# A change to a kernel

A Trainium2 kernel in raw Bass. Each change is traced through the code before it is run; then its result is given, and at the end why.

## The inputs

The reference program's inputs, by name, type and shape:

~~~text
x: float32 [4, 256, 256]
fside_BxSxS_0: float32 [4, 256, 256]
cond_512: float32 [4, 64]
L0_cond_w: float32 [256]
L0_cond_u: float32 [256]
L0_attn_W: float32 [256, 256]
L0_attn_g1: float32 [16]
L0_attn_g2: float32 [16]
L0_attn_g3: float32 [16]
L0_cond2_w: float32 [256]
L0_cond2_u: float32 [256]
L0_ffn_weight: bfloat16 [256, 256]
L0_ffn_bias: bfloat16 [256]
L1_cond_w: float32 [256]
L1_cond_u: float32 [256]
L1_attn_w_q: float32 [256, 256]
L1_attn_w_k: float32 [256, 256]
L1_attn_w_v: float32 [256, 256]
L1_attn_w_o: float32 [256, 256]
L1_cond2_w: float32 [256]
L1_cond2_u: float32 [256]
L1_ffn_w1: float32 [1024, 256]
L1_ffn_w2: float32 [256, 1024]
~~~

## The kernel

This version passes the check below. Parts that the changes do not touch are left out, as marked.

~~~python
from contextlib import ExitStack
import numpy as np
import concourse.bass as bass
from concourse import mybir
ALU = mybir.AluOpType
ACT = mybir.ActivationFunctionType
AX = mybir.AxisListType.X
F32 = mybir.dt.float32
BF16 = mybir.dt.bfloat16
F16 = mybir.dt.float16
UP = 1024.0
FP8 = mybir.dt.float8e4
P = 128
B, T, C = 4, 256, 256
HALF = C // P
TT = T // P
SEG = HALF * T
N = B * SEG
H, D = 16, 16
SLOT = 32
CH = 4
PAIRS = H // 2
LAYERS = 4
HID = 4 * C
EXP30 = float(np.exp(np.float32(30.0)))
ROUND = 12582912.0
EPS_RMS = float(np.finfo(np.float32).eps)
EPS_Q8 = 1e-6
EPS_BIT = 1e-5
BLOCKED = -1e30
QSCALE = float(D) ** -0.5
LOADS = ["ld_k0", "ld_k1", "ld_k2", "ld_k3", "ld_x0", "ld_x1", "ld_x2", "ld_x3", "ld_vec", "ld_cond",
         "ld_ident", "ld_attn0p", "ld_gains", "ld_gcol", "ld_attn0", "ld_ffn0", "ld_attn1", "ld_rope", "ld_w1", "ld_w2"]
STEPS = [
# ... lines 35 to 46 left out
    "wabs_done", "wsum_done", "wscale_done", "wround_done", "wq_done", "tok_done", "x3_done", "xqb_done",
    "xqtr_done", "xqT_done", "po1_free", "g3tr_done", "g3_done", "hid_done", "relu_done", "rowscale_done", "sqr_done", "hq_done", "hqtr_done",
    "hqT_done", "ffn1_done", "res_done", "stored0", "stored1",
]
def build(nc, xT_d, kT_d, vec_d, cond_d, gains_d, gcol_d, attn0_d, attn0p_d, ffn0_d, bias0_d, attn1_d, w1_d, w2_d,
          ident_d, rope_d, out_d):
    ctx = ExitStack()
    with ctx:
        def sb(name, shape, dt=F32):
            return ctx.enter_context(nc.sbuf_tensor(name, shape, dt))
        S = {n: ctx.enter_context(nc.semaphore(n)) for n in LOADS + STEPS}
# ... lines 58 to 62 left out
        G = [sb(f"G{l}", [P, N]) for l in range(LAYERS)]
        RING = 3
        DT = [sb(f"DT{i}", [P, SEG + 8]) for i in range(2)]
# ... lines 66 to 98 left out
        WIDE = 3 * D
        kv = kpf[:, 0:2 * TT * H * WIDE].rearrange("p (n r s) -> p n r s", n=2, s=WIDE)
        TP = [sb(f"TP{i}", [P, CH, T]) for i in range(4)]
        E = sb("E", [P, 6, 2, 2 * T])
# ... lines 103 to 115 left out
        wsc = cond[:, 2, 16:24]
        fs = cond[:, 0:2, :].rearrange("p n (a b c) -> p (n a) b c", a=2, b=16)
        def f16(i, half):
            return TP[i][:].rearrange("p c t -> p (c t)").bitcast(F16)[:, half * CH * T:(half + 1) * CH * T] \
                .rearrange("p (c t) -> p c t", c=CH)
# ... lines 121 to 144 left out
        hrelu = [fwd[:, 1 + i].rearrange("p n c -> p (n c)") for i in range(2)]
        hsq = [ek[:, SEG:3 * SEG], mid[:, 1].rearrange("p n c -> p (n c)")]
        hqb = [kT[:, i * HID // 2:(i + 1) * HID // 2].bitcast(BF16) for i in range(2)]
        hqT = [kT[:, HID + i * HID // 2:HID + (i + 1) * HID // 2].bitcast(BF16) for i in range(2)]
        PS = ctx.enter_context(nc.psum_tensor("PS", [P, 4, 512], F32))
        PM = ctx.enter_context(nc.psum_tensor("PM", [P, 2, 512], F32))
        PO = ctx.enter_context(nc.psum_tensor("PO", [P, 2, 512], F32))
        def seg(b, lo=0, n=SEG):
            return slice(b * SEG + lo, b * SEG + lo + n)
        def wkv_at(n):
            return n // B, n % B, n % RING
        RAMP = 2
        BEFORE = 3 * B - 1
        FILL = (2, 2, 1, 2, 1, 2, 2, 1)
        PART_AT = {}
        for at in range(B * PAIRS):
            for _ in range(FILL[at % PAIRS]):
                n, part = divmod(len(PART_AT), 5)
                if n + RAMP < BEFORE:
                    PART_AT[n + RAMP, part] = at
        LATE = {BEFORE + 1: (0, 0, 2, 6, 8), BEFORE + 2: (3, 4, 6, 9, 11),
                BEFORE + 3: (7, 8, 10, 13, 14), BEFORE + 4: (11, 12, 14, 17, 18)}
        PREP = {1: 1, 2: PAIRS, 3: 2 * PAIRS}
        def parts(p):
            return [key for key, at in PART_AT.items() if at == p]
        def steps0(p, part, lag):
            return [n for n in range(RAMP, BEFORE) if PART_AT[n, part] + lag == p]
        def steps1(p, i, lag=0):
            return [n for n, at in LATE.items() if at[i] + lag == p]
        def prep(p, lag):
            return [b for b, at in PREP.items() if at + lag == p]
        def added(n):
            return 16 * len([m for m in range(1, n + 1) if m % 2 == n % 2])
        SLOTS0 = B * PAIRS + 7
        TILES = B * TT
        LEAD = 4
        HID_AT = (17, 19, 25, 27, 33, 34, 39, 40)
        SQUARE_AT = (17, 19, 25, 27, 34, 34, 39, 40)
        TURN_AT = (21, 23, 29, 31, 36, 37, 41, 42)
        DOWN_AT = (22, 24, 30, 32, 38, 40, 42, 43)
        PROJ_AT = (13, 21, 29, 35)
        ROWS_AT = (15, 23, 31, 37)
        X_AT = (16, 24, 32, 38)
        G3_AT = (12, 20, 28, 30)
        TURNY_AT = (11, 19, 27, 34)
        QK_AT = (-PAIRS, -PAIRS, 0, 1, 7, 8, 15, 16)
        ROT_AT = (-PAIRS, -PAIRS, 0, 1, 8, 9, 16, 17)
        SLOTS1 = range(-PAIRS, DOWN_AT[-1] + 1)
        def max_bank(n):
            return 0 if n == 1 else 2
        def hid_bank(t):
            return 0 if t >= TILES - 4 and t % 2 else 2
        def tiles(table, p):
            return [t for t, at in enumerate(table) if at == p]
        def again_at(p):
            q, odd = divmod(p + 2, 2)
            return [] if odd or not 0 <= q < B * CH else [divmod(q, CH)]
        def turny_at(p):
            return tiles(TURNY_AT, p)
        def downs(p):
            return len([t for t in range(4) if DOWN_AT[t] < p])
        PO1, DOWN_USES = {}, {}
        for p in SLOTS1:
            for b in turny_at(p):
                PO1["rows", b] = len(PO1)
            for key in again_at(p):
                PO1[("again",) + key] = len(PO1)
            for t in tiles(TURN_AT, p):
                PO1["hidden", t] = len(PO1)
            for b in tiles(X_AT, p):
                PO1["x", b] = len(PO1)
            for t in tiles(DOWN_AT, p):
                DOWN_USES[t] = len(PO1)
        block = ctx.enter_context(nc.Block())
# ... lines 219 to 248 left out
        def _(pool):
            count = [0]
            def link(ins):
                count[0] += 1
                ins.then_inc(S["pool_chain"], 1)
                pool.wait_ge(S["pool_chain"], count[0])
            def add_mid(n):
                r, o = n % RING, n % 2
                pool.wait_ge(S["mv_done"], n + 1)
                pool.wait_ge(S["scan_done"], 4 * n + 2)
                nc.gpsimd.dma_start(fwd[:, r], mid[:, o], accum_op=ALU.add).then_inc(S[f"mid_added{o}"], 16)
            def add_back(n):
                r, o = n % RING, n % 2
                pool.wait_ge(S[f"mid_added{o}"], added(n))
                pool.wait_ge(S["scan_done"], 4 * n + 4)
                nc.gpsimd.dma_start(fwd[:, r], bwd[:, o], accum_op=ALU.add).then_inc(S[f"back_added{o}"], 16)
            nc.gpsimd.memset(lnmin[:], 2.0 ** -60).then_inc(S["ln_bias"], 1)
            nc.gpsimd.memset(epsc[:], EPS_RMS).then_inc(S["pads_set"], 1)
# ... lines 267 to 269 left out
            pool.wait_ge(S["cond_tanh"], 1)
            nc.gpsimd.tensor_scalar(fb[:], cth[:], 0.05, 0.45, ALU.mult, ALU.add).then_inc(S["decay_ready"], 1)
            link(nc.gpsimd.tensor_scalar(dtf[:], cth[:], 0.25, 0.75, ALU.mult, ALU.add))
            pool.wait_ge(S["decay_exp"], 2)
            for l in range(LAYERS):
# ... lines 275 to 298 left out
            for p in SLOTS1:
                for b in range(1, B):
# ... lines 301 to 305 left out
                    for u in range(TT):
                        pool.wait_ge(S["rope_done"], TT * b + u + 1)
                        for n, rows in enumerate((kq, kk)):
                            dst = kp[:, b % 2, rows, :][:, u * H:(u + 1) * H, 0:D]
                            nc.gpsimd.tensor_tensor(dst, rot1[u][:, n * H:(n + 1) * H, :],
                                                    rot2[u][:, n * H:(n + 1) * H, :],
                                                    ALU.add).then_inc(S["qkp_done"], 1)
                for n in steps1(p, 1):
                    add_mid(n)
# ... lines 315 to 317 left out
        def _(act):
            nc.scalar.preload_act_table_set("exp_and_others")
            def tanh(s, b):
                if s == 0:
                    act.wait_ge(S[f"ld_x{b}"], 16)
                else:
                    act.wait_ge(S["x_done"], B * (s - 1) + b + 1)
                if s == 1:
                    act.wait_ge(S["proj0_done"], b + 1)
                if s == 2:
                    act.wait_ge(S["xq8_done"], b + 1)
                if s == 3:
                    act.wait_ge(S["vproj_done"], b + 1)
                nc.scalar.activation(sg[:, seg(b)], xT[:, seg(b)], ACT.Tanh, scale=0.5).then_inc(S["tanh_done"], 1)
            def prepare(n):
                l, b, r = wkv_at(n)
# ... lines 334 to 337 left out
                for h in range(HALF):
                    nc.scalar.activation(mid[:, n % 2, 0, h * T:(h + 1) * T], kT[:, seg(b, h * T, T)], ACT.Exp,
                                         bias=vec[:, 1, l, h:h + 1]).then_inc(S["prep_done"], 1)
                if n == 0:
                    act.wait_ge(S["decay_ready"], 1 + LAYERS)
                if n >= 2:
                    act.wait_ge(S["scan_done"], 4 * (n - 1))
                nc.scalar.activation(DT[n % 2][:, 0:SEG].rearrange("p (h t) -> p h t", t=T)[:, :, 1:T],
                                     dec[:, l, b, :, None].broadcast_to([P, HALF, T - 1]),
                                     ACT.Copy).then_inc(S["prep_done"], 1)
            def wkv(n):
                l, b, r = wkv_at(n)
                if n == 0:
                    act.wait_ge(S["den_early"], 1)
                else:
                    act.wait_ge(S[f"back_added{n % 2}"], added(n))
                nc.scalar.activation(fwd[:, r, 0], fwd[:, r, 0], ACT.Ln, bias=lnmin[:]).then_inc(S["ln_done"], 1)
                act.wait_ge(S["ln_done"], n + 1)
                nc.scalar.activation(fwd[:, r, 0], fwd[:, r, 0], ACT.Exp, scale=-1.0).then_inc(S["rec_done"], 1)
            for b in range(B):
                act.wait_ge(S[f"ld_k{b}"], 16)
                nc.scalar.activation(ek[:, seg(b)], kT[:, seg(b)], ACT.Exp).then_inc(S["ek_raw"], 1)
                if b == 0:
                    act.wait_ge(S["ld_vec"], 16)
                    nc.scalar.activation(ew[:], vec[:, 0], ACT.Exp).then_inc(S["decay_exp"], 1)
                    act.wait_ge(S["decay_exp"], 1)
                    nc.scalar.activation(dw[:], ew[:], ACT.Exp, scale=-1.0).then_inc(S["decay_exp"], 1)
                    act.wait_ge(S["cond_sum"], 1)
                    nc.scalar.activation(cth[:], csum[:], ACT.Tanh, scale=0.5).then_inc(S["cond_tanh"], 1)
                    act.wait_ge(S["decay_edge"], 3)
                    prepare(0)
# ... lines 369 to 375 left out
            def square0(b):
                act.wait_ge(S["proj0_done"], b + 1)
                if b >= 1:
                    act.wait_ge(S["ss0_done"], b)
                nc.scalar.activation(sq, PM[:, 0, :], ACT.Square).then_inc(S["sq0_done"], 1)
            def rms(b):
                act.wait_ge(S["ss0_done"], b + 1)
                if b >= 1:
                    act.wait_ge(S["k0_done"], b)
                act.wait_ge(S["pads_set"], 1)
                nc.scalar.activation(rs[:], ss[:], ACT.Ln, scale=1.0 / D, bias=epsc[:]).then_inc(S["rs0_done"], 1)
                act.wait_ge(S["rs0_done"], 2 * b + 1)
                nc.scalar.activation(rs[:], rs[:], ACT.Exp, scale=-0.5).then_inc(S["rs0_done"], 1)
            def weight_abs(n):
                act.wait_ge(S[f"ld_w{n + 1}"], 16)
                nc.scalar.activation(wjunk, (w1f, w2f)[n], ACT.Abs,
                                     accum_out=wsc[:, n:n + 1]).then_inc(S["wabs_done"], 1)
            def weight_round(n):
                act.wait_ge(S["wscale_done"], 1)
                w = (w1f, w2f)[n]
                nc.scalar.activation(w, w, ACT.Copy, scale=wsc[:, 4 + n:5 + n],
                                     bias=ROUND).then_inc(S["wround_done"], 1)
            def kT_copy(b, k):
                act.wait_ge(S["ktr0_done"], HALF * b + k + 1)
                if b >= 2:
                    act.wait_ge(S["qk0_done"], PAIRS * (b - 2) + 4 * k + 4)
                rows = PM[:, k, :].rearrange("p (c t) -> p c t", t=T)
                nc.scalar.activation(khigh[b % 2][:, 2 * k:2 * k + 2], rows, ACT.Copy).then_inc(S["kT0_done"], 1)
                nc.scalar.activation(qhigh[b % 2][:, 2 * k:2 * k + 2], rows, ACT.Copy,
                                     scale=gq[:]).then_inc(S["kT0_done"], 1)
            def yT_copy(b, turned, used, done, scale=1.0):
                act.wait_ge(S[turned], b + 1)
                if b >= 1:
                    act.wait_ge(S[used], b)
                nc.scalar.activation(yT[:], PM[:, 1, :].rearrange("p (h t) -> p h t", h=HALF),
                                     ACT.Copy, scale=scale).then_inc(S[done], 1)
            def rows_copy(q, bank, ready, used, done):
                act.wait_ge(S[ready], q + 1)
                if q >= 2:
                    act.wait_ge(S[used], q - 1)
                nc.scalar.activation(yc[:, q % 2], PO[:, bank, 0:T], ACT.Copy).then_inc(S[done], 1)
            def turned_copy(o):
                act.wait_ge(S["pv2_done"], 2 * o + 2)
                if o >= 2:
                    act.wait_ge(S["out0_done"], o // 2)
                nc.scalar.activation(yB[:, o % 2], PO[:, 1, (o % 2) * T:(o % 2 + 1) * T],
                                     ACT.Copy, scale=gv[:]).then_inc(S["bc_done"], 1)
            square0(0)
            prepare(2)
            rms(0)
            weight_abs(0)
            act.wait_ge(S["gains_done"], 1)
            for k in range(HALF):
                kT_copy(0, k)
            for p in range(SLOTS0):
                b, j = divmod(p, PAIRS)
                if p < B * PAIRS:
                    act.wait_ge(S["qk0_done"], p + 1)
                    if p >= 6:
                        act.wait_ge(S["pv2_done"], (p - 6) // 2 + 1)
                    nc.scalar.activation(E[:, p % 6], PS[:, 2 * (p % 2):2 * (p % 2) + 2, :], ACT.Exp,
                                         bias=negc[:], scale=escale[:]).then_inc(S["e0_done"], 1)
                if p == 0:
                    weight_abs(1)
                if p == 1:
                    wkv(1)
                if j == 2 and 1 <= b <= B:
                    yT_copy(b - 1, "ytr0_done", "out0_done", "yT0_done", gv[:])
                if p % 2 == 0 and 0 <= p // 2 - 1 < B * CH:
                    rows_copy(p // 2 - 1, 0, "pv0_done", "turned0_done", "rows0_done")
                for bb in prep(p, 1):
                    square0(bb)
                for bb in prep(p, 3):
                    rms(bb)
                for bb in prep(p, 5):
                    kT_copy(bb, 0)
                for bb in prep(p, 7):
                    kT_copy(bb, 1)
                if p % 4 == 3 and p >= 7 and (p - 7) // 4 < B * HALF:
                    turned_copy((p - 7) // 4)
                for n in steps0(p, 4, 3):
                    wkv(n)
                for n in steps0(p, 0, -2):
                    prepare(n)
                if p in (3, 5):
                    weight_round((p - 3) // 2)
                if p == 28:
                    prepare(BEFORE)
                if p == 32:
                    for bb in range(B - 1):
                        tanh(1, bb)
            tanh(1, B - 1)
            for b in range(B):
                act.wait_ge(S["ffn0_done"], b + 1)
                nc.scalar.activation(y8[:, b], PS[:, b, :], ACT.Copy, scale=sc8[:, 5:6]).then_inc(S["y8_done"], 1)
                if b >= 1:
                    tanh(2, b - 1)
            tanh(2, B - 1)
            def hqT_copy(t):
                act.wait_ge(S["hqtr_done"], t + 1)
                if t >= 2:
                    act.wait_ge(S["ffn1_done"], t - 1)
                nc.scalar.activation(hqT[t % 2], PO[:, 1, :].bitcast(BF16), ACT.Copy,
                                     bias=-128.0).then_inc(S["po1_free"], 1)
            def square(t):
                act.wait_ge(S["relu_done"], t + 1)
                if t >= 2:
                    act.wait_ge(S["hq_done"], t - 1)
                nc.scalar.activation(hsq[t % 2], hrelu[t % 2], ACT.Square).then_inc(S["sqr_done"], 1)
            def tanh_rows(b):
                act.wait_ge(S["out1_done"], b + 1)
                nc.scalar.activation(sg[:, seg(b)], PM[:, 1, :], ACT.Tanh, scale=0.5).then_inc(S["tanh_done"], 1)
                nc.scalar.activation(x3tok[b], PM[:, 1, :].rearrange("p (u c) -> p u c", u=TT),
                                     ACT.Copy).then_inc(S["x3_done"], 1)
            def g3_copy(b):
                act.wait_ge(S["g3tr_done"], b + 1)
                nc.scalar.activation(G[3][:, seg(b)], PM[:, 0, :], ACT.Copy).then_inc(S["g3_done"], 1)
            def yT1_copy(b):
                act.wait_ge(S["ytr1_done"], b + 1)
                if b >= 1:
                    act.wait_ge(S["out1_done"], b)
                nc.scalar.activation(yT[:], PO[:, 1, :].rearrange("p (h t) -> p h t", h=HALF),
                                     ACT.Copy).then_inc(S["po1_free"], 1)
            def again_copy(b, c):
                act.wait_ge(S["qre_done"], CH * b + c + 1)
                if b >= 2:
                    act.wait_ge(S["s1_done"], 2 * PAIRS * (b - 1))
                nc.scalar.activation(qT1[b % 2][:, c, :], PO[:, 1, 0:T], ACT.Copy).then_inc(S["po1_free"], 1)
            def v1_copy(b):
                act.wait_ge(S["vproj_done"], b + 1)
                act.wait_ge(S["wq_done"], 2)
                if b >= 3:
                    act.wait_ge(S["pv1_done"], CH * (b - 2))
                nc.scalar.activation(vt[:, b % 3, :, 0:D], (PS[:, 3, :], PM[:, 0, :])[b > 0].rearrange("p (h d) -> p h d", d=D),
                                     ACT.Copy).then_inc(S["v1_done"], 1)
            def qTb_copy(b):
                act.wait_ge(S["qtr_done"], b + 1)
                if b >= 2:
                    act.wait_ge(S["mx_mm_done"], PAIRS * (b - 1))
                nc.scalar.activation(qTb[b % 2], PM[:].rearrange("p k (c t) -> p (k c) t", t=T),
                                     ACT.Copy).then_inc(S["qTb_done"], 1)
            def kT1_copy(b):
                act.wait_ge(S["ktr_done"], b + 1)
                if b >= 3:
                    act.wait_ge(S["s1_done"], 2 * PAIRS * (b - 2))
                if b >= 2:
                    act.wait_ge(S["mx_mm_done"], PAIRS * (b - 1))
                rows = (PS[:, 0:2], PM[:])[b > 0]
                if b >= 1:
                    nc.scalar.activation(kTb[b % 2], rows.rearrange("p k (c t) -> p (k c) t", t=T),
                                         ACT.Copy).then_inc(S["kTb_done"], 1)
                else:
                    act.wait_ge(S["kTb_done"], 1)
                nc.scalar.activation(kT1[b % 3][:], rows.rearrange("p k (c t) -> p (k c) t", t=T),
                                     ACT.Copy).then_inc(S["kT1_done"], 1)
            for p in SLOTS1:
                b, j = p // PAIRS, p % PAIRS
                if 0 <= p < B * PAIRS:
                    if p >= 4:
                        act.wait_ge(S["pv1_done"], (p - 4) // 2 + 1)
                    for i in range(2):
                        act.wait_ge(S["s1_done"], 2 * p + i + 1)
                        nc.scalar.activation(E[:, p % 4, i, 0:384], PS[:, i, 0:384], ACT.Exp,
                                             scale=QSCALE).then_inc(S["e1_done"], 1)
                for bb in turny_at(p):
                    yT1_copy(bb)
                for bb, c in again_at(p):
                    again_copy(bb, c)
                if p % 2 == 0 and 0 <= (p - 2) // 2 < B * CH:
                    rows_copy((p - 2) // 2, 0, "pv1_done", "turned1_done", "rows1_done")
                for t in tiles(TURN_AT, p):
                    hqT_copy(t)
                if j == 1 and b + 1 < B:
                    v1_copy(b + 1)
                if j == 2 and b + 1 < B:
                    qTb_copy(b + 1)
                if j == 3 and b + 1 < B:
                    kT1_copy(b + 1)
                for bb in tiles(G3_AT, p):
                    g3_copy(bb)
                for bb in tiles(PROJ_AT, p):
                    tanh_rows(bb)
                for t in tiles(SQUARE_AT, p):
                    square(t)
                for n in steps1(p, 0, -1):
                    prepare(n)
                for n in steps1(p, 3):
                    nc.scalar.preload_act_table_set("natural_log_exp_and_others")
                    if n == BEFORE + 1:
                        wkv(BEFORE)
                    wkv(n)
        @block.vector
        def _(dve):
            count = [0]
            def link(ins):
                count[0] += 1
                ins.then_inc(S["dve_chain"], 1)
                dve.wait_ge(S["dve_chain"], count[0])
            def gate(n):
                l, b, r = wkv_at(n)
                dve.wait_ge(S["rec_done"], n + 1)
                if n == 0:
                    dve.wait_ge(S["num_early"], 1)
                nc.vector.scalar_tensor_tensor(G[l][:, seg(b)], fwd[:, r, 0], 1e8, fwd[:, r, 1], ALU.min,
                                               ALU.mult).then_inc(S["gate_ready"], 1)
            def inputs(n):
                l, b, r = wkv_at(n)
                if l == 0:
                    dve.wait_ge(S["ek_raw"], b + 1)
                    dve.wait_ge(S["decay_ready"], 1)
                    link(nc.vector.tensor_scalar(ek[:, seg(b)], ek[:, seg(b)], EXP30, None, ALU.min))
                    nc.vector.scalar_tensor_tensor(ekv[:, seg(b)], kT[:, seg(b)], fb[:, b:b + 1], ek[:, seg(b)],
                                                   ALU.mult, ALU.mult).then_inc(S["ekv_done"], 1)
                dve.wait_ge(S["prep_done"], 3 * n + 2)
                nc.vector.tensor_scalar(mid[:, n % 2, 0], mid[:, n % 2, 0], EXP30, None,
                                        ALU.min).then_inc(S["m_done"], 1)
                dve.wait_ge(S["m_done"], n + 1)
                nc.vector.scalar_tensor_tensor(mid[:, n % 2, 1], kT[:, seg(b)], fb[:, b:b + 1], mid[:, n % 2, 0],
                                               ALU.mult, ALU.mult).then_inc(S["mv_done"], 1)
            def ahead(n, i):
                l, b, r = wkv_at(n)
                dve.wait_ge(S["prep_done"], 3 * n + 3)
                dve.wait_ge(S["ekv_done"], b + 1)
                if n >= RING:
                    dve.wait_ge(S["gate_ready"], n + 1 - RING)
                src = (ek, ekv)[i]
                nc.vector.tensor_tensor_scan(fwd[:, r, i], DT[n % 2][:, 0:SEG], src[:, seg(b)], 0.0, ALU.mult,
                                             ALU.add).then_inc(S["scan_done"], 1)
            def behind(n, i):
                l, b, r = wkv_at(n)
                if n >= 3:
                    dve.wait_ge(S[f"back_added{n % 2}"], added(n - 2))
                src = (ek, ekv)[i]
                nc.vector.tensor_tensor_scan(bwd[:, n % 2, i, 0:SEG - 1][:, ::-1], src[:, seg(b, 1, SEG - 1)][:, ::-1],
                                             DT[n % 2][:, 1:SEG][:, ::-1], 0.0, ALU.add,
                                             ALU.mult).then_inc(S["scan_done"], 1)
            def summed(n, i, done):
                dve.wait_ge(S["decay_edge"], 3)
                dve.wait_ge(S["scan_done"], 4 * n + 2 + 2 * i)
                link(nc.vector.tensor_tensor(fwd[:, n, i], fwd[:, n, i], bwd[:, n, i], ALU.add))
                dve.wait_ge(S["mv_done"], n + 1)
                nc.vector.tensor_tensor(fwd[:, n, i], fwd[:, n, i], mid[:, n, i], ALU.add).then_inc(S[done], 1)
            def gated(s, b):
                dve.wait_ge(S["tanh_done"], B * s + b + 1)
                dve.wait_ge(S["gate_ready"], B * s + b + 1)
                nc.vector.scalar_tensor_tensor(sg[:, seg(b)], sg[:, seg(b)], 1.0, G[s][:, seg(b)], ALU.add,
                                               ALU.mult).then_inc(S["a_done"], 1)
            def sums0(b):
                dve.wait_ge(S["sq0_done"], b + 1)
                nc.vector.tensor_reduce(ss[:], sq.rearrange("p (h d) -> p h d", d=D), AX,
                                        ALU.add).then_inc(S["ss0_done"], 1)
            def normed(b):
                dve.wait_ge(S["rs0_done"], 2 * b + 2)
                if b >= 2:
                    dve.wait_ge(S["ktr0_done"], HALF * (b - 1))
                    dve.wait_ge(S["pv0_done"], CH * (b - 1))
                for n in range(2):
                    ins = nc.vector.scalar_tensor_tensor(kv[:, b % 2, :, n * D:(n + 1) * D],
                                                         PM[:, 0, :].rearrange("p (h d) -> p h d", d=D), UP,
                                                         rs[:, :, None].broadcast_to([P, TT * H, D]),
                                                         ALU.mult, ALU.mult)
                ins.then_inc(S["k0_done"], 1)
            def low_parts(b, k):
                dve.wait_ge(S["kT0_done"], 2 * (HALF * b + k) + 2)
                rows, cs = PM[:, k, :].rearrange("p (c t) -> p c t", t=T), slice(2 * k, 2 * k + 2)
                nc.vector.scalar_tensor_tensor(khl[b % 2][:, cs], khigh[b % 2][:, cs], gcol[:, 2:3], rows, ALU.mult,
                                               ALU.add).then_inc(S["qT0_done"], 1)
                nc.vector.scalar_tensor_tensor(qlow[b % 2][:, cs], rows, gq[:], qhigh[b % 2][:, cs], ALU.mult,
                                               ALU.subtract).then_inc(S["qT0_done"], 1)
            def residual(done, n, s, b):
                dve.wait_ge(S[done], n)
                nc.vector.tensor_tensor(xT[:, seg(b)], PM[:, 1, :], xT[:, seg(b)], ALU.add).then_inc(S["x_done"], 1)
            dve.wait_ge(S["ld_cond"], 16)
            nc.vector.tensor_reduce(csum[:], cond[:], AX, ALU.add).then_inc(S["cond_sum"], 1)
            inputs(0)
            ahead(0, 0)
# ... lines 652 to 678 left out
            def links(q):
                b, c = divmod(q, CH)
                rows = PO[:, 0, T:2 * T].rearrange("p (u g e) -> p u g e", u=TT, g=4)
                rec = rrec[:, q % 4].rearrange("p g u -> p u g")
# ... lines 683 to 697 left out
            def weight_scale():
                dve.wait_ge(S["wsum_done"], 1)
                link(nc.vector.tensor_scalar(wsc[:, 2:4], PO[:, 1, 0:2], 1.0 / (HID * C), EPS_BIT, ALU.mult,
                                             ALU.max))
                link(nc.vector.reciprocal(wsc[:, 4:6], wsc[:, 2:4]))
                link(nc.vector.tensor_reduce(sc8[:, 2:3], PO[:, 1, P:2 * P], AX, ALU.max))
                link(nc.vector.tensor_scalar(sc8[:, 2:3], sc8[:, 2:3], EPS_Q8, None, ALU.max))
                link(nc.vector.reciprocal(sc8[:, 6:7], sc8[:, 2:3]))
                nc.vector.tensor_scalar(w8q[:], w8[:], sc8[:, 6:7], None, ALU.mult,
                                        saturate=False).then_inc(S["wscale_done"], 1)
            def weight_ternary(n):
                w, q = ((w1f, w1q), (w2f, w2q))[n]
                dve.wait_ge(S["wround_done"], n + 1)
                link(nc.vector.tensor_scalar(q, w, -ROUND, 1.0, ALU.add, ALU.min))
                nc.vector.tensor_scalar(q, q, -1.0, None, ALU.max).then_inc(S["wq_done"], 1)
            def largest(b):
                dve.wait_ge(S["a_done"], B + b + 1)
                link(nc.vector.tensor_reduce(pm[:, b:b + 1], sg[:, seg(b)], AX, ALU.max, apply_absolute_value=True))
            for p in range(SLOTS0):
                b, j = divmod(p, PAIRS)
                for bb in prep(p, 4):
                    normed(bb)
# ... lines 720 to 784 left out
            for b in range(B):
                dve.wait_ge(S["y8_done"], b + 1)
                for h in range(HALF):
                    link(nc.vector.tensor_scalar(y8[:, b, h * T:(h + 1) * T], y8[:, b, h * T:(h + 1) * T],
                                                 bias8[:, h:h + 1], None, ALU.add))
                nc.vector.tensor_tensor(xT[:, seg(b)], xT[:, seg(b)], y8[:, b], ALU.add).then_inc(S["x_done"], 1)
                if b == 1:
                    gated(2, 0)
            def rotary(b, u):
                ps = PM[:, u, :].rearrange("p (h d) -> p h d", d=D)
                swapped = PM[:, u, :].rearrange("p (h a e) -> p h a e", a=2, e=D // 2)[:, :, ::-1, :]
                dve.wait_ge(S["qkproj_done"], TT * b + u + 1)
                if b >= 1:
                    dve.wait_ge(S["qkp_done"], 2 * (TT * (b - 1) + u + 1))
                rows = 2 * H
                first = nc.vector.tensor_tensor(rot1[u], ps, rope[:, u, 0, None, :].broadcast_to([P, rows, D]), ALU.mult)
                sines = rope[:, u, 1, :].rearrange("p (a e) -> p a e", a=2)
                nc.vector.tensor_tensor(rot2[u].rearrange("p h (a e) -> p h a e", a=2), swapped,
                                        sines[:, None].broadcast_to([P, rows, 2, D // 2]),
                                        ALU.mult).then_inc(S["rope_done"], 1)
                link(first)
                if b == 0:
                    dve.wait_ge(S["rope_done"], u + 1)
                    dst = kp[:, 0].rearrange("p (n u h) s -> p n u h s", n=2, u=TT)[:, :, u, :, 0:D]
                    nc.vector.tensor_tensor(dst, rot1[u].rearrange("p (n h) d -> p n h d", n=2),
                                            rot2[u].rearrange("p (n h) d -> p n h d", n=2),
                                            ALU.add).then_inc(S["qkp_done"], 2)
            def negmax(n):
                b, j = divmod(n, PAIRS)
                dve.wait_ge(S["mx_mm_done"], n + 1)
                if j == 0:
                    dve.wait_ge(S["qtr_done"], b + 1)
                for u, (lo, hi) in enumerate(((0, P), (P, 3 * P))):
                    at0 = max_bank(n)
                    nc.vector.tensor_reduce(kp[:, b % 2, u * H + 2 * j:u * H + 2 * j + 2, D], PS[:, at0:at0 + 2, lo:hi], AX,
                                            ALU.max, negate=True).then_inc(S["negmax_done"], 1)
            def heads_out(q):
                b, c = divmod(q, CH)
                rows = PO[:, 0, T:2 * T].rearrange("p (u g e) -> p u g e", u=TT, g=4)
                dve.wait_ge(S["turned1_done"], q + 1)
                link(nc.vector.reciprocal(rrec[:, q % 4].rearrange("p g u -> p u g"), rows[:, :, :, D]))
                if b >= 1 and c == 0:
                    dve.wait_ge(S["ytr1_done"], b)
                nc.vector.tensor_tensor(ytok[:, :, c * 64:(c + 1) * 64].rearrange("p u (g d) -> p u g d", g=4),
                                        rows[:, :, :, 0:D],
                                        rrec[:, q % 4].rearrange("p g u -> p u g")[:, :, :, None]
                                        .broadcast_to([P, TT, 4, D]), ALU.mult).then_inc(S["y1_done"], 1)
            def gated_rows(b):
                dve.wait_ge(S["tanh_done"], 3 * B + b + 1)
                dve.wait_ge(S["g3_done"], b + 1)
                nc.vector.scalar_tensor_tensor(sg[:, seg(b)], sg[:, seg(b)], 1.0, G[3][:, seg(b)], ALU.add,
                                               ALU.mult).then_inc(S["a_done"], 1)
            def quantise(b):
                f = fs[:, b]
                if b >= 2:
                    dve.wait_ge(S["xqtr_done"], b - 1)
                dve.wait_ge(S["a_done"], 3 * B + b + 1)
                a = sg[:, seg(b)].rearrange("p (u c) -> p u c", u=TT)
                link(nc.vector.tensor_reduce(f[:, 0], a, AX, ALU.max, apply_absolute_value=True))
                link(nc.vector.tensor_scalar(f[:, 1], f[:, 0], EPS_BIT, None, ALU.max))
                link(nc.vector.reciprocal(f[:, 2], f[:, 1]))
                link(nc.vector.tensor_scalar(f[:, 3], f[:, 2], 127.0, None, ALU.mult))
                for u in range(TT):
                    link(nc.vector.tensor_scalar(xrnd[b % 2][:, u], a[:, u], f[:, 3, u:u + 1], ROUND, ALU.mult,
                                                 ALU.add))
                nc.vector.tensor_scalar(xqb[b % 2], xrnd[b % 2], -ROUND, 127.0, ALU.add,
                                        ALU.min).then_inc(S["xqb_done"], 1)
                link(nc.vector.tensor_scalar(f[:, 4], f[:, 1], wsc[:, 2:3], 1.0 / 127.0, ALU.mult, ALU.mult))
                link(nc.vector.tensor_tensor(f[:, 5], f[:, 4], f[:, 4], ALU.mult))
            def xqT_copy(b):
                dve.wait_ge(S["xqtr_done"], b + 1)
                nc.vector.tensor_copy(xqT[b].rearrange("p u k t -> p (u k t)"),
                                      PO[:, 1, 0:SEG // 2].bitcast(BF16)).then_inc(S["po1_free"], 1)
            def relu(t):
                b, u = divmod(t, TT)
                f = fs[:, b]
                dve.wait_ge(S["hid_done"], t + 1)
                if t >= 2:
                    dve.wait_ge(S["sqr_done"], t - 1)
                nc.vector.tensor_scalar(hrelu[t % 2], PS[:, hid_bank(t):hid_bank(t) + 2, :], 0.0, None, ALU.max,
                                        ALU.max, accum_out=f[:, 6, u:u + 1]).then_inc(S["relu_done"], 1)
            def row_scales(t):
                b, u = divmod(t, TT)
                f = fs[:, b, :, u:u + 1]
                dve.wait_ge(S["relu_done"], t + 1)
                link(nc.vector.tensor_tensor(f[:, 7], f[:, 6], f[:, 6], ALU.mult))
                link(nc.vector.tensor_scalar(f[:, 8], f[:, 7], f[:, 5], EPS_BIT, ALU.mult, ALU.max))
                link(nc.vector.reciprocal(f[:, 9], f[:, 8]))
                link(nc.vector.tensor_scalar(f[:, 10], f[:, 9], f[:, 5], 127.0, ALU.mult, ALU.mult))
            def hidden_q(t):
                b, u = divmod(t, TT)
                dve.wait_ge(S["sqr_done"], t + 1)
                if t >= 2:
                    dve.wait_ge(S["hqtr_done"], t - 1)
                nc.vector.tensor_scalar(hqb[t % 2], hsq[t % 2], fs[:, b, 10, u:u + 1], 128.0, ALU.mult,
                                        ALU.add).then_inc(S["hq_done"], 1)
                f = fs[:, b, :, u:u + 1]
                link(nc.vector.tensor_scalar(f[:, 11], f[:, 8], wsc[:, 3:4], 1.0 / 127.0, ALU.mult, ALU.mult))
            def final(t):
                b, u = divmod(t, TT)
                dve.wait_ge(S["ffn1_done"], t + 1)
                dve.wait_ge(S["x3_done"], b + 1)
                if t >= 2:
                    dve.wait_ge(S[f"stored{t % 2}"], 16 * (t // 2))
                nc.vector.scalar_tensor_tensor(otile[:, t % 2], PO[:, 1 if t < 4 else 0, 0:C], fs[:, b, 11, u:u + 1], x3tok[b][:, u],
                                               ALU.mult, ALU.add).then_inc(S["res_done"], 1)
            for p in SLOTS1:
                b, j = p // PAIRS, p % PAIRS
                if 0 <= p + LEAD < B * PAIRS:
                    negmax(p + LEAD)
                if p % 2 == 1 and 0 <= (p - 3) // 2 < B * CH:
                    heads_out((p - 3) // 2)
                if p == -PAIRS:
                    dve.wait_ge(S["ld_rope"], 16)
                for t in tiles(ROT_AT, p):
                    rotary(t // TT, t % TT)
                for bb in tiles(PROJ_AT, p - 1):
                    gated_rows(bb)
                for t in tiles(HID_AT, p - 1):
                    hidden_q(t)
                for t in tiles(HID_AT, p):
                    relu(t)
                    row_scales(t)
                for bb in tiles(X_AT, p):
                    xqT_copy(bb)
                for bb in tiles(ROWS_AT, p):
                    quantise(bb)
                for t in tiles(DOWN_AT, p):
                    final(t)
                if p == -PAIRS + 3:
                    dve.wait_ge(S["ktr_done"], 1)
                    nc.vector.tensor_copy(kTb[0], PS[:, 0:2].rearrange("p k (c t) -> p (k c) t",
                                                                       t=T)).then_inc(S["kTb_done"], 1)
                if p in (-2, 5, 13):
                    gated(2, {-2: 1, 5: 2, 13: 3}[p])
                for n in steps1(p, 4):
                    if n == BEFORE + 1:
                        gate(BEFORE)
                    gate(n)
                for n in steps1(p, 0):
                    inputs(n)
                for n in steps1(p, 1):
                    ahead(n, 0)
                for n in steps1(p, 1, 1):
                    ahead(n, 1)
                for n in steps1(p, 2):
                    behind(n, 0)
                for n in steps1(p, 2, 1):
                    behind(n, 1)
        @block.tensor
        def _(pe):
            def project0(b):
                pe.wait_ge(S["a_done"], b + 1)
                if b == 0:
                    pe.wait_ge(S["ld_attn0"], 16)
                else:
                    pe.wait_ge(S["qT0_done"], 4 * b - 2)
                for u in range(TT):
                    for k in range(HALF):
                        ins = nc.tensor.matmul(PM[:, 0, u * C:(u + 1) * C], sg[:, seg(b, k * T + u * P, P)],
                                               w0[:, 0, k, :], start=(k == 0), stop=(k == HALF - 1))
                ins.then_inc(S["proj0_done"], 1)
            def turn0(b, k):
                if k == 0:
                    pe.wait_ge(S["k0_done"], b + 1)
                elif b >= 2:
                    pe.wait_ge(S["x_done"], b - 1)
                for c in (2 * k, 2 * k + 1):
                    for u in range(TT):
                        at = (c % 2) * T + u * P
                        for g in range(4):
                            ins = nc.tensor.matmul(PM[SLOT * g:SLOT * (g + 1), k, at:at + P],
                                                   kv[:, b % 2, u * H + 4 * c + g, 0:SLOT], ident[:],
                                                   start=True, stop=True)
                ins.then_inc(S["ktr0_done"], 1)
            def turn(b, first, done, wait):
                for s, n in wait:
                    pe.wait_ge(S[s], n)
                for c in range(CH):
                    for u in range(TT):
                        src = kp[:, b % 2, first + u * H + 4 * c:first + u * H + 4 * c + 4, :]
                        at = (c % 2) * T + u * P
                        ins = nc.tensor.transpose(PM[:, c // 2, at:at + P], src.rearrange("p g s -> p (g s)"), ident[:])
                ins.then_inc(S[done], 1)
            def scores0(p):
                b, j = divmod(p, PAIRS)
                c = j // 2
                if j % 4 == 0:
                    pe.wait_ge(S["qT0_done"], 4 * b + 2 + j // 2)
                if p >= 2:
                    pe.wait_ge(S["e0_done"], p - 1)
                for u in range(TT):
                    for i in range(2):
                        r = SLOT * (2 * (j % 2) + i)
                        for n, q in enumerate((qhigh, qlow)):
# ... lines 980 to 983 left out
            def values0(q):
                b, c = divmod(q, CH)
                pe.wait_ge(S["e0_done"], 2 * q + 2)
                if q == 0:
# ... lines 988 to 1010 left out
            def turn_rows(q, bank, ready, done):
                pe.wait_ge(S[ready], q + 1)
                for u in range(TT):
                    ins = nc.tensor.transpose(PO[:, bank, T + u * P:T + (u + 1) * P], yc[:, q % 2, u * P:(u + 1) * P],
                                              ident[:])
                ins.then_inc(S[done], 1)
            def turn_y(b, done, wait):
                for s, n in wait:
                    pe.wait_ge(S[s], n)
                for h in range(HALF):
                    for u in range(TT):
                        ins = nc.tensor.transpose(PM[:, 1, h * T + u * P:h * T + (u + 1) * P],
                                                  ytok[:, u, h * P:(h + 1) * P], ident[:])
                ins.then_inc(S[done], 1)
            def project_out(w, ready, n, done):
                pe.wait_ge(S[ready], n)
                for o in range(HALF):
                    for k in range(HALF):
                        ins = nc.tensor.matmul(PM[:, 1, o * T:(o + 1) * T], w[:, k, o * P:(o + 1) * P], yT[:, k, :],
                                               start=(k == 0), stop=(k == HALF - 1))
                ins.then_inc(S[done], 1)
# ... lines 1032 to 1050 left out
            for p in range(SLOTS0):
                b, j = divmod(p, PAIRS)
                if p < B * PAIRS:
                    scores0(p)
# ... lines 1055 to 1103 left out
            def project_v(b):
                if b == 0:
                    pe.wait_ge(S["y8_done"], B)
                else:
                    pe.wait_ge(S["rope_done"], TT * b + 1)
                at = (PS[:, 3], PM[:, 0])[b > 0]
                for u in range(TT):
                    for k in range(HALF):
                        ins = nc.tensor.matmul(at[:, u * C:(u + 1) * C], sg[:, seg(b, k * T + u * P, P)],
                                               w1a[:, k, 2, :], start=(k == 0), stop=(k == HALF - 1))
                ins.then_inc(S["vproj_done"], 1)
# ... lines 1115 to 1131 left out
            ROWS = SLOT
            def maxima(n):
                b, j = divmod(n, PAIRS)
                c = j // 2
                if j == 0:
# ... lines 1137 to 1145 left out
                else:
                    pe.wait_ge(S["negmax_done"], 2 * n)
                rounded = [t for t, at in enumerate(HID_AT) if at < n - LEAD]
                if rounded:
                    pe.wait_ge(S["relu_done"], len(rounded))
# ... lines 1151 to 1159 left out
            def scores1(p):
                b, j = divmod(p, PAIRS)
                c = j // 2
                if j % 2 == 0:
# ... lines 1164 to 1178 left out
            def values1(q):
                b, c = divmod(q, CH)
                pe.wait_ge(S["e1_done"], 4 * q + 4)
                if c == 0:
# ... lines 1183 to 1192 left out
            def free1(key, down):
                pe.wait_ge(S["po1_free"], PO1[key])
                if down:
                    pe.wait_ge(S["res_done"], down)
            def turn_again(b, c):
                pe.wait_ge(S["negmax_done"], 2 * (PAIRS * b + 2 * c + 2))
                free1(("again", b, c), downs(PAIRS * b + 2 * c - 2))
                for u in range(TT):
                    src = kp[:, b % 2, u * H + 4 * c:u * H + 4 * c + 4, :]
                    ins = nc.tensor.transpose(PO[:, 1, u * P:(u + 1) * P], src.rearrange("p g s -> p (g s)"), ident[:])
                ins.then_inc(S["qre_done"], 1)
            def turn_y1(b):
                pe.wait_ge(S["y1_done"], CH * (b + 1))
                free1(("rows", b), downs(TURNY_AT[b]))
                for h in range(HALF):
                    for u in range(TT):
                        ins = nc.tensor.transpose(PO[:, 1, h * T + u * P:h * T + (u + 1) * P],
                                                  ytok[:, u, h * P:(h + 1) * P], ident[:])
                ins.then_inc(S["ytr1_done"], 1)
            def turn_gates(b):
                pe.wait_ge(S["gate_ready"], 3 * B + b + 1)
                pe.wait_ge(S["kT1_done"], min(b + 3, B))
                if b >= 1:
                    pe.wait_ge(S["g3_done"], b)
                for u in range(TT):
                    for k in range(HALF):
                        at = u * C + k * P
                        ins = nc.tensor.transpose(PM[:, 0, at:at + P], G[3][:, seg(b, k * T + u * P, P)], ident[:])
                ins.then_inc(S["g3tr_done"], 1)
# ... lines 1222 to 1236 left out
            def turn_x(b):
                pe.wait_ge(S["xqb_done"], b + 1)
                free1(("x", b), downs(X_AT[b]))
                for u in range(TT):
                    for k in range(HALF):
                        at = (u * HALF + k) * P
                        ins = nc.tensor.transpose(PO[:, 1, 0:SEG // 2].bitcast(BF16)[:, at:at + P],
                                                  xqb[b % 2][:, u, k * P:(k + 1) * P], identb[:])
                ins.then_inc(S["xqtr_done"], 1)
            def hidden(t):
                b, u = divmod(t, TT)
                pe.wait_ge(S["po1_free"], PO1["x", b] + 1)
                pe.wait_ge(S["wq_done"], 2)
                pe.wait_ge(S["negmax_done"], 2 * min(HID_AT[t] + LEAD + 1, B * PAIRS))
                if hid_bank(t) == 0:
                    pe.wait_ge(S["e1_done"], 2 * B * PAIRS)
# ... lines 1253 to 1260 left out
            def turn_hidden(t):
                pe.wait_ge(S["hq_done"], t + 1)
                free1(("hidden", t), downs(TURN_AT[t]))
                for k in range(HID // P):
                    ins = nc.tensor.transpose(PO[:, 1, :].bitcast(BF16)[:, k * P:(k + 1) * P],
                                              hqb[t % 2][:, k * P:(k + 1) * P], identb[:])
                ins.then_inc(S["hqtr_done"], 1)
            def down(t):
                bank = 1 if t < 4 else 0
# ... lines 1270 to 1280 left out
            for p in SLOTS1:
# ... lines 1282 to 1292 left out
                if p % 2 == 1 and 0 <= (p - 3) // 2 < B * CH:
                    turn_rows((p - 3) // 2, 0, "rows1_done", "turned1_done")
                for t in tiles(QK_AT, p):
                    project_qk(t // TT, t % TT)
                if j == 1 and b + 1 < B:
# ... lines 1298 to 1303 left out
                if j == 3 and 0 < b + 1 < B:
                    turn(b + 1, TT * H, "ktr_done", [("qTb_done", b + 2)])
                for bb in tiles(G3_AT, p):
                    turn_gates(bb)
                for bb in tiles(PROJ_AT, p):
                    project_rows(bb)
                for t in tiles(TURN_AT, p):
                    turn_hidden(t)
                for bb in tiles(X_AT, p):
                    turn_x(bb)
                for t in tiles(HID_AT, p):
                    hidden(t)
                for t in tiles(DOWN_AT, p):
                    down(t)
def _channel_major(a):
    return np.ascontiguousarray(a.transpose(2, 0, 1).reshape(HALF, P, B, T).transpose(1, 2, 0, 3)).reshape(P, N)
def _by_rows(a, k):
    return a.reshape(k, P, -1).transpose(1, 0, 2)
def _rope_tables():
    t = np.arange(T, dtype=np.float32)
    inv = (np.float32(1.0) / np.float32(10000.0) ** (np.arange(0, D, 2, dtype=np.float32) / np.float32(D)))
    f = np.outer(t, inv.astype(np.float32)).astype(np.float32)
    cos, sin = np.cos(f), np.sin(f)
    both = np.stack([np.concatenate([cos, cos], 1), np.concatenate([-sin, sin], 1)], 1)
    return np.ascontiguousarray(both.reshape(TT, P, 2, D).transpose(1, 0, 2, 3).astype(np.float32))
def kernel(x, fside_BxSxS_0, cond_512, L0_cond_w, L0_cond_u, L0_attn_W, L0_attn_g1, L0_attn_g2, L0_attn_g3,
# ... lines 1330 to 1333 left out
    A = np.asarray
# ... lines 1335 to 1360 left out
    args = [nc.dram_tensor("in_" + n, a.shape, mybir.dt.from_np(a.dtype), kind="ExternalInput").ap() for n, a in data.items()]
    out = nc.dram_tensor("out", (B * T, C), F32, kind="ExternalOutput").ap()
# ... lines 1363 to 1366 left out
~~~

## The check

Each version is built for the chip and then run in the instruction-level simulator with its race detector on. The run must end, and the outputs must be finite and agree with the reference within bounds. A version can fail by a data race, a semaphore race, a deadlock, NaN or inf, wrong values, a read of memory that it has not written, or a refusal by the build. The simulator fills memory that was never written with NaN and refuses most reads of bytes that still belong to an earlier tile.

## Change 1, to the kernel above

~~~diff
--- before.py
+++ after.py
@@ -482,6 +482,14 @@
                 if t >= 2:
                     act.wait_ge(S["hq_done"], t - 1)
                 nc.scalar.activation(hsq[t % 2], hrelu[t % 2], ACT.Square).then_inc(S["sqr_done"], 1)
+            def hidden_q(t):
+                b, u = divmod(t, TT)
+                act.wait_ge(S["sqr_done"], t + 1)
+                act.wait_ge(S["rowscale_done"], t + 1)
+                if t >= 2:
+                    act.wait_ge(S["hqtr_done"], t - 1)
+                nc.scalar.activation(hqb[t % 2], hsq[t % 2], ACT.Copy, scale=fs[:, b, 10, u:u + 1],
+                                     bias=128.0).then_inc(S["hq_done"], 1)
             def tanh_rows(b):
                 act.wait_ge(S["out1_done"], b + 1)
                 nc.scalar.activation(sg[:, seg(b)], PM[:, 1, :], ACT.Tanh, scale=0.5).then_inc(S["tanh_done"], 1)
@@ -543,6 +551,8 @@
                     again_copy(bb, c)
                 if p % 2 == 0 and 0 <= (p - 2) // 2 < B * CH:
                     rows_copy((p - 2) // 2, 0, "pv1_done", "turned1_done", "rows1_done")
+                for t in tiles(HID_AT, p - 1):
+                    hidden_q(t)
                 for t in tiles(TURN_AT, p):
                     hqT_copy(t)
                 if j == 1 and b + 1 < B:
@@ -870,15 +880,8 @@
                 link(nc.vector.tensor_tensor(f[:, 7], f[:, 6], f[:, 6], ALU.mult))
                 link(nc.vector.tensor_scalar(f[:, 8], f[:, 7], f[:, 5], EPS_BIT, ALU.mult, ALU.max))
                 link(nc.vector.reciprocal(f[:, 9], f[:, 8]))
-                link(nc.vector.tensor_scalar(f[:, 10], f[:, 9], f[:, 5], 127.0, ALU.mult, ALU.mult))
-            def hidden_q(t):
-                b, u = divmod(t, TT)
-                dve.wait_ge(S["sqr_done"], t + 1)
-                if t >= 2:
-                    dve.wait_ge(S["hqtr_done"], t - 1)
-                nc.vector.tensor_scalar(hqb[t % 2], hsq[t % 2], fs[:, b, 10, u:u + 1], 128.0, ALU.mult,
-                                        ALU.add).then_inc(S["hq_done"], 1)
-                f = fs[:, b, :, u:u + 1]
+                nc.vector.tensor_scalar(f[:, 10], f[:, 9], f[:, 5], 127.0, ALU.mult,
+                                        ALU.mult).then_inc(S["rowscale_done"], 1)
                 link(nc.vector.tensor_scalar(f[:, 11], f[:, 8], wsc[:, 3:4], 1.0 / 127.0, ALU.mult, ALU.mult))
             def final(t):
                 b, u = divmod(t, TT)
@@ -900,8 +903,6 @@
                     rotary(t // TT, t % TT)
                 for bb in tiles(PROJ_AT, p - 1):
                     gated_rows(bb)
-                for t in tiles(HID_AT, p - 1):
-                    hidden_q(t)
                 for t in tiles(HID_AT, p):
                     relu(t)
                     row_scales(t)
~~~

### Trace

1. The hunks in order.
- Hunk 1 adds an ACT function `hidden_q(t)`. It waits on `sqr_done`, `rowscale_done` and `hqtr_done`, reads `hsq[t % 2]` and `fs[:, b, 10, u:u + 1]`, writes `hqb[t % 2]` and increments `hq_done`.
- Hunk 2 calls it in the ACT loop for `tiles(HID_AT, p - 1)`, after `rows_copy` and before `hqT_copy`.
- Hunk 3 removes the DVE `hidden_q` with its waits on `sqr_done` and `hqtr_done`. The write of `f[:, 10]` loses `link` and increments `rowscale_done`; the write of `f[:, 11]` moves into `row_scales`.
- Hunk 4 removes the DVE call.

2. Names. `"rowscale_done"` stands in the printed `STEPS` list, so `S["rowscale_done"]` exists. The only printed increment is the new one, once per tile in tile order, so `rowscale_done >= t + 1` means the f10 of tile t is written. `hq_done` now has one incrementer, on ACT.

3. Operand legality. The new activation is `ACT.Copy` with a [128, 1] fp32 scale in SBUF and an immediate bias. `weight_round` has that same form, `scale=wsc[:, 4 + n:5 + n], bias=ROUND`, and the Trainium skill gives ACTIVATE as `func(scale * in + bias)` with each of the two an immediate or a per-partition pointer. Input `hsq` has 1024 fp32 elements; output `hqb` is 512 fp32 columns seen as 1024 bf16. The shapes match, and both are SBUF.

4. Values. The old form multiplied, then added 128; the new one does one fused multiply-add. The result lies in 128 to 255, where bf16 steps by 1, so the write rounds to an integer as before. `hqT_copy` still subtracts 128. A difference could only come from near-tie values.

5. Does f10 or f11 lose an order? f10 reads f9 and f5, both closed by `link`. f10 is read only by the ACT function, behind `rowscale_done`. f11 reads f8, linked two instructions earlier, and `wsc[:, 3:4]`, linked in `weight_scale`. f11 itself is linked, and `final(t)` reads it later on DVE. `fs` is indexed by b and u, so no tile overwrites the row of another. Closed.

6. Is the write of `hqb` by ACT ordered after DVE reads of `kT`? `hqb` covers kT columns 0 to 1023, which are `seg(0)` and `seg(1)`. The last DVE reads there are `inputs(12)` and `inputs(13)`, which increment `mv_done`. Pool waits `mv_done` in `add_mid(n)`, then `add_back(n)` waits `mid_added`, and ACT's `wkv(n)` waits `back_added`. With BEFORE = 11, `LATE[12][3]` = 2 and `LATE[13][3]` = 6, both before the first `hidden_q` at p = 18. That chain closes it.

7. Overwrite by later tiles. `hidden_q(t)` for t >= 2 waits `hqtr_done >= t - 1`, so `turn_hidden(t - 2)` has read the buffer. `square(t)` waits `hq_done >= t - 1`, so `hsq[t % 2]` has been read before it is replaced. Closed for memory.

8. New question: both `square` and `hidden_q` now sit on the in-order ACT queue, where `hidden_q(t)` waits for `square(t)`. Is `square(t)` always issued first? The function waits `act.wait_ge(S["sqr_done"], t + 1)`. The only printed increment is in `square`, called by `for t in tiles(SQUARE_AT, p)`. Within one p, the ACT loop issues `hidden_q` before `hqT_copy` and the other copies, and `square` near the end.

9. The tables by hand. `HID_AT` is (17, 19, 25, 27, 33, 34, 39, 40), so `hidden_q` comes at p = 18, 20, 26, 28, 34, 35, 40, 41. `SQUARE_AT` is (17, 19, 25, 27, 34, 34, 39, 40).
- t = 0: square at 17, `hidden_q` at 18. Square is earlier.
- t = 1: 19 and 20. Earlier.
- t = 2: 25 and 26; t = 3: 27 and 28. Earlier.
- t = 4: square at 34, `hidden_q` at 34. The same slot.
- t = 5: 34 and 35. t = 6: 39 and 40. t = 7: 40 and 41, where p = 41 lies within SLOTS1, whose last slot is 43.

10. Slot p = 34 on ACT. At this point four squares have been issued, t = 0 to 3, so `sqr_done` can reach at most 4. Before `hidden_q` this slot issues `yT1_copy(3)`, since `TURNY_AT[3]` is 34, and no square. `again_at(34)` gives q = 18, which is outside B * CH = 16. `rows_copy((34 - 2) // 2)` has q = 16 and is also excluded. Then `tiles(HID_AT, 33)` is [4], and `hidden_q(4)` issues `act.wait_ge(S["sqr_done"], 5)`. The fifth increment belongs to `square(4)`, which stands later in this same iteration, behind the wait on the same queue. ACT therefore blocks on an increment that only ACT itself can issue.

11. Can another engine supply the increment? The printed code increments `sqr_done` nowhere else, and the ACT loop is printed whole. Parts of `hidden` and `down` on PE are left out; nothing is guessed of them. `sqr_done` appears in the printed DVE code only as a wait of `relu`. The earlier placement worked because DVE did the waiting at p = 34 while ACT went on to reach `square(4)`.

12. What follows the block. `hq_done` stays at 4, so `turn_hidden(4)` at `TURN_AT[4]` = 36 waits for 5 without end. DVE reaches `relu(6)` at p = 39, which needs `sqr_done >= 5` and also blocks; `final(4)` at p = 38 needs `ffn1_done >= 5`, which lies downstream of the hidden turn, so DVE blocks there first. No engine frees another.

13. Earlier slots. For t = 0 to 3 the added waits are on producers issued earlier: `rowscale_done` at t + 1 comes from `row_scales(t)` on DVE at p = 17, 19, 25, 27. DVE at those slots needs nothing that sits behind ACT's `hidden_q(t)`, since `relu(t)` needs only `square(t - 2)`. Those slots run.

14. Weighing. Memory order, names, operands and values close in steps 2 to 7. The order of `hidden_q(4)` before `square(4)` on one queue is certain on every schedule and is met at slot 34, with no printed race before it. The forecast is a run that stops for ever with ACT waiting on `sqr_done` at 5.

Verdict before the run: it deadlocks (chance of passing: 2 in 100).

### Result

The version deadlocked.

~~~text
DeadlockException: Deadlock detected!
simulate(): machine quiescent with 5 timeline(s) still parked — deadlock:
  Core 0: ACT waits for an instruction of its own.
  Core 0: ACT is stuck at I-1030 (EventSemaphore, just before kernel.py:491): sqr_done (Sem215) is 4 and must be >= 5. ACT I-1034 (Activation, kernel.py:484) would add 1, but comes 3 instructions after this wait, on the same engine; 3 more instructions would add to it.
  Core 0: PE is stuck at I-4073 (EventSemaphore, just before kernel.py:1266): hq_done (Sem216) is 4 and must be >= 5. ACT I-1031 (Activation, kernel.py:491) would add 1, but comes 1 instruction after I-1030, where ACT is stuck; 3 more instructions would add to it.
  Core 0: DVE is stuck at I-2039 (EventSemaphore, just before kernel.py:845): tanh_done (Sem144) is 15 and must be >= 16. ACT I-1043 (Activation, kernel.py:495) would add 1, but comes 8 instructions after I-1030, where ACT is stuck.
  Core 0: PL is stuck at I-4197 (EventSemaphore, just after kernel.py:310): barrier_Pool_Activation_PE_DVE_SP_gather (Sem96) is 0 and must be >= 4. ACT I-4188 (Drain, just after kernel.py:478) would add 1, but comes 27 instructions after I-1030, where ACT is stuck; 3 more instructions would add to it.
  Core 0: SP is stuck at I-83 (DMACopy, kernel.py:245): res_done (Sem220) is 4 and must be >= 5. DVE I-2065 (TensorScalarPtr, kernel.py:892) would add 1, but comes 15 instructions after I-2039, where DVE is stuck; 3 more instructions would add to it.
~~~

## Trying a fix

Steps 8 to 10 found this fault: ACT is stuck at I-1030, kernel.py:491, with `sqr_done` at 4 and 5 needed, while I-1034, `square(4)`, stands behind it on ACT. A repair must issue `square(4)` before `hidden_q(4)`. Only entry 4 of `SQUARE_AT` shares its slot; 33 equals `HID_AT[4]`.

~~~diff
--- before.py
+++ after.py
@@ -180,5 +180,5 @@
         LEAD = 4
         HID_AT = (17, 19, 25, 27, 33, 34, 39, 40)
-        SQUARE_AT = (17, 19, 25, 27, 34, 34, 39, 40)
+        SQUARE_AT = (17, 19, 25, 27, 33, 34, 39, 40)
         TURN_AT = (21, 23, 29, 31, 36, 37, 41, 42)
         DOWN_AT = (22, 24, 30, 32, 38, 40, 42, 43)
~~~

At p = 33 `square(4)` waits for `relu(4)`, which DVE issues in that slot and which needs only `square(2)` from ACT's squares. The only other ACT work now passed is `yT1_copy(3)`, whose producer stands at PE slot 34. Every later `square(t)` precedes its `hidden_q(t)`. The new risks are a left-out PE wait ahead of `hidden(4)`, and a value or race that the deadlock hid; both look small. Chance of passing: 91 in 100.

The patched version passed the check.

The run confirms the order: `square(4)` in slot 33 ends the deadlock, and nothing it hid failed; it was not run on a chip. The patch cures the fault and keeps `hidden_q` on ACT. It changes one other order on ACT: `yT1_copy(3)` now queues behind `square(4)` and its wait for `relu(4)`. That "producer stands at PE slot 34" rests on `TURNY_AT[3]`; the call of `turn_y1` is left out.

## Why change 1 failed

The deciding rule is an engine's in-order queue: a wait placed ahead of its only increment on that queue never ends. It is stated by the message's "on the same engine" and by the Trainium skill, which calls ScalarE's queue strict FIFO. Before the change DVE held this wait, so ACT could go on to the square. A chip would hang too, since no other engine raises `sqr_done` in the printed code; not run.

The trace in hindsight. The forecast of the trace was right. Step 10 decided it, with step 9's table, and the patched version bears it out.

Step 6 is false in "`LATE[12][3]` = 2 and `LATE[13][3]` = 6": those are the entries at index 2; index 3 holds 6 and 9, still before 18.

Step 12 is false in "so DVE blocks there first": DVE stops earlier, in `gated_rows(3)` at p = 36, because `tanh_rows(3)` at slot 35 is behind ACT's stuck wait. So "DVE reaches `relu(6)` at p = 39" is false too.

Step 13 is false in "`relu(t)` needs only `square(t - 2)`": it also waits `hid_done`, whose producer `hidden` is partly left out.

Step 5 is false in "linked two instructions earlier": f8 is three before f11.

Step 8 is false in "and the other copies": `yT1_copy`, `again_copy` and `rows_copy` stand before `hidden_q` in the loop, as steps 1 and 10 have it; `square` still comes after it.

To carry over. When work moves to an engine that also runs its producer, compare the two slot tables entry by entry, and within an equal slot the order of the calls: a wait that cannot reach its count without an increment that comes later on the same in-order queue never ends.
